# A change to a kernel

A Trainium2 kernel in raw Bass. Each change is traced through the code before it is run; then its result is given, and at the end why.

## The inputs

From the reference program:

~~~python
kernel_name = 'mk_gnn_resnorm_d4_gnn_r16_b4ee9a'
~~~

The reference program's inputs, by name, type and shape:

~~~text
x: float32 [6250, 128]
src: int32 [200000]
dst: int32 [200000]
edge_attr_3: float32 [200000, 3]
edge_weight1: float32 [200000, 1]
L0_gnn_t_emb: float32 [128]
L0_gnn_g1: float32 [128]
L0_gnn_bn1: float32 [128]
L0_gnn_W1: float32 [128, 128]
L0_gnn_b1: float32 [128]
L0_gnn_Wt1: float32 [128, 128]
L0_gnn_bt1: float32 [128]
L0_gnn_g2: float32 [128]
L0_gnn_bn2: float32 [128]
L0_gnn_W2: float32 [128, 128]
L0_gnn_b2: float32 [128]
L0_gnn_Wt2: float32 [128, 128]
L0_gnn_bt2: float32 [128]
L1_gnn_W: float32 [128, 128]
L1_gnn_att_src: float32 [4, 32]
L1_gnn_att_dst: float32 [4, 32]
L1_gnn_bias: float32 [128]
L2_gnn_Wq: float32 [128, 128]
L2_gnn_bq: float32 [128]
L2_gnn_Wk: float32 [128, 128]
L2_gnn_bk: float32 [128]
L2_gnn_Wv: float32 [128, 128]
L2_gnn_bv: float32 [128]
L2_gnn_We1: float32 [128, 1]
L2_gnn_be1: float32 [128]
L2_gnn_We2: float32 [8, 128]
L2_gnn_be2: float32 [8]
L2_gnn_Wo: float32 [128, 128]
L2_gnn_bo: float32 [128]
L2_gnn_ln_g: float32 [128]
L2_gnn_ln_b: float32 [128]
L3_gnn_W_msg: float32 [256, 128]
L3_gnn_b_msg: float32 [128]
L3_gnn_W_upd: float32 [256, 128]
L3_gnn_b_upd: float32 [128]
~~~

## The kernel

This version passes the check below. Parts that the changes do not touch are left out, as marked.

~~~python
import itertools
import math
from contextlib import ExitStack
import concourse.bass as bass
from concourse import mybir
F32 = mybir.dt.float32
BF16 = mybir.dt.bfloat16
I32 = mybir.dt.int32
ALU = mybir.AluOpType
ACT = mybir.ActivationFunctionType
AX = mybir.AxisListType
P = 128
N = 6250
C = 128
E = 200000
# ... lines 16 to 20 left out
EP = 125
EC = E // EP
G = 2
# ... lines 24 to 29 left out
BODY = 16
HALF = BODY // 2
QUARTER = BODY // 4
QUARTERS = BODY // QUARTER
GB = BODY // G
# ... lines 35 to 37 left out
T = NG * G
IT = T // BODY
# ... lines 40 to 44 left out
assert NB % BC == 0 and EP * EC == E and EC % BODY == 0 and T % P == 0
# ... lines 46 to 54 left out
class Link:
    def __init__(self, sem):
        self.sem, self.base, self.n, self.turn, self.per = sem, 0, 0, 0, 0
    def loop(self, turn, per):
        self.base += self.n
        self.turn, self.per, self.n = turn, per, 0
    def end(self, turns):
        assert self.n == self.per, (self.n, self.per)
        self.base += turns * self.per
        self.turn, self.per, self.n = 0, 0, 0
    def __call__(self, eng, ins):
        ins.then_inc(self.sem, 1)
        self.n += 1
        eng.wait_ge(self.sem, self.turn * self.per + self.base + self.n)
class Bufs:
    pass
def allocate(nc, ctx, a, out):
# ... lines 72 to 82 left out
    k.sem = phase_sem
# ... lines 84 to 94 left out
    k.ramp = sb("ramp", [P, P])
# ... lines 96 to 107 left out
    k.wide = k.acc[:, 0:BODY * 2 * C].rearrange("p (m c) -> p m c", c=2 * C)
    k.maxa = sb("maxa", [P, NB * H1])
    k.idx = sb("idx", [P, T + BODY], I32)
    k.loc = sb("loc", [P, T + G])
    k.cut = sb("cut", [P, T])
    k.block_of = {"dst": sb("block_dst", [1, NG + 1], I32), "src": sb("block_src", [1, NG + 1], I32)}
    k.big = sb("big", [P, T * H2])
    sizes = (BODY * A2, BODY * P, 2 * G * P, 4 * G * C)
    room = sb("room", [P, sum(sizes)])
    ends = [sum(sizes[:m + 1]) for m in range(4)]
    k.gat = room[:, 0:ends[0]].rearrange("p (m c) -> p m c", c=A2)
# ... lines 119 to 122 left out
    k.stage = sb("stage", [P, BODY], I32)
# ... lines 124 to 127 left out
    k.psum = [k.psum_pair[i // 2][:, i % 2 * 512:(i % 2 + 1) * 512] for i in range(8)]
    k.w = {n: sb("m_" + n, [P, C]) for n in MATS}
    k.top = {n: sb("t_" + n, [P, C]) for n in HALVES}
    k.bot = {n: sb("b_" + n, [P, C]) for n in HALVES}
    k.v = {n: sb("v_" + n, [P, C]) for n in VECS + ATTS}
    k.be2 = sb("be2", [P, H2])
    k.temb = sb("temb", [P, 1])
    k.be1 = sb("be1", [P, 1])
# ... lines 136 to 145 stand in the diff
    k.raw_s, k.raw_d = k.acc[0:EP, 0:EC].bitcast(I32), k.acc[0:EP, EC:2 * EC].bitcast(I32)
    k.shifted = k.acc[0:EP, 2 * EC:3 * EC].bitcast(I32)
    k.scan, k.posf = k.acc[0:EP, 3 * EC:4 * EC], k.acc[0:EP, 0:EC]
    lasting = lambda name: ctx.enter_context(nc.semaphore(name))
    k.gathered = [lasting(f"gathered{i}") for i in range(BODY)]
    k.gathered_base = 0
    k.const = lasting("const")
    k.passed = lasting("passed")
    return k
def load_phase(nc, k):
# ... lines 156 to 159 left out
    with nc.Block() as block:
        @block.sync
        def _(sp):
            count = [0]
            def load(dst, src):
                sp.dma_start(dst, src).then_inc(loaded, 16)
                count[0] += 16
            load(k.raw_s, a["src"].rearrange("(p c) -> p c", p=EP))
            load(k.raw_d, a["dst"].rearrange("(p c) -> p c", p=EP))
            load(k.w_f, a["edge_weight1"].rearrange("(p c) o -> p (c o)", p=EP))
# ... lines 170 to 185 left out
        def _(act):
            act.wait_ge(filled, 2)
            half = P * T // 2 // P
            rows = k.by_src_dram.rearrange("(p s r) f -> p s (r f)", p=P, s=2)
            for s in range(2):
                act.dma_start(rows[:, s, :], pattern[:, 0:half * 4]).then_inc(zero_done, 16)
            rows = k.by_dst_dram.rearrange("(p s r) f -> p s (r f)", p=P, s=2)
            for s in range(2):
                act.dma_start(rows[:, s, :], pattern[:, half * 4:half * 6]).then_inc(zero_done, 16)
            act.wait_ge(zero_done, 64)
        @block.gpsimd
        def _(pool):
            pool.iota(k.ramp_i[:, :], pattern=[[1, P]], base=0, channel_multiplier=0).then_inc(iotas, 1)
            pool.iota(k.idx[:, 0:NG], pattern=[[1, NG]], base=0, channel_multiplier=0).then_inc(iotas, 1)
            pool.iota(k.row_i[:, :], pattern=[[1, 1]], base=0, channel_multiplier=1).then_inc(iotas, 1)
        @block.vector
        def _(dve):
            half = P * T // 2 // P
            link(dve, dve.memset(pattern[:, 0:half * 6], 0.0))
            p4 = pattern[:, 0:half * 4].rearrange("p (r f) -> p r f", f=4)
            p2 = pattern[:, half * 4:half * 6].rearrange("p (r f) -> p r f", f=2)
            dve.memset(p4[:, :, 1:2], PAD).then_inc(filled, 1)
            dve.memset(p2[:, :, 1:2], PAD).then_inc(filled, 1)
            dve.memset(k.ones[:, :], 1.0)
            dve.wait_ge(iotas, 3)
            dve.tensor_copy(k.loc[:, 0:NG], k.idx[:, 0:NG])
            link(dve, dve.tensor_copy(k.ramp[:, :], k.ramp_i[:, :]))
            link(dve, dve.tensor_copy(k.row[:, :], k.row_i[:, :]))
            dve.tensor_scalar(k.ident[:, :], k.ramp[:, :], k.row[:, 0:1], None, ALU.is_equal)
            dve.tensor_scalar(k.below[:, :], k.ramp[:, :], k.row[:, 0:1], None, ALU.is_gt)
            dve.tensor_scalar(k.upto[:, :], k.ramp[:, :], k.row[:, 0:1], None, ALU.is_ge).then_inc(k.const, 1)
def fields_phase(nc, k):
    link = Link(k.sem("field_step"))
# ... lines 219 to 225 stand in the diff
                link(dve, dve.tensor_scalar(k.shifted, raw, P - 1, None, ALU.bitwise_and))
                link(dve, dve.tensor_copy(loc, k.shifted))
class Rank:
    def __init__(self, k, key):
        self.k, self.key = k, key
        self.counted, self.summed, self.rounded, self.ended, self.compared, self.tabled, self.tabled_read, \
            self.picked, self.merged = (k.sem(f"{key}_{s}") for s in (
                "counted", "summed", "rounded", "ended", "compared", "tabled", "tabled_read", "picked", "merged"))
        self.link = Link(k.sem(key + "_step"))
        self.spans = [(lo, min(lo + 512, EC)) for lo in range(0, EC, 512)]
        self.cnt = k.tmp[:, 0:NB]
        self.col_i, self.col = k.st[0:NB, 0, 0:1].bitcast(I32), k.st[0:NB, 0, 1:2]
        self.group = k.loc[0:NB, 0:NG]
        self.past = k.cut[0:NB, 0:NG]
    def tensor(self, pe):
        k, ps, cnt = self.k, self.k.psum, self.cnt
        pe.wait_ge(self.counted, 1)
        pe.matmul(ps[0][:, 0:NB], k.ones[0:EP, :], cnt[0:EP, :], start=True, stop=True)
        pe.matmul(ps[1][0:EP, 0:NB], k.below[0:EP, 0:EP], cnt[0:EP, :], start=True, stop=True)
        pe.matmul(ps[2][0:NB, 0:1], cnt[0:EP, :], k.ones[0:EP, 0:1], start=True, stop=True)\
# ... lines 246 to 253 left out
        def add(rows, start, stop):
            for m, (lo, up) in enumerate(self.spans):
                last = pe.matmul(ps[m][0:EP, 0:up - lo], k.ident[0:EP, 0:EP], rows[:, lo:up], start=start,
# ... lines 257 to 259 left out
        with pe.Fori(0, NB) as b:
# ... lines 261 to 263 left out
    def vector(self, dve):
        k, ps, link, cnt = self.k, self.k.psum, self.link, self.cnt
        hi = {"src": k.shi, "dst": k.dhi}[self.key]
# ... lines 267 to 270 left out
        with dve.Fori(0, NB) as b:
            link.loop(b, 1)
            link(dve, dve.tensor_scalar(k.mask, hi, k.ramp[0:EP, bass.ds(b, 1)], 0.0, ALU.is_equal,
                                        ALU.add, accum_out=cnt[0:EP, bass.ds(b, 1)]))
        link.end(NB)
        dve.sem_inc(self.counted, 1)
# ... lines 277 to 280 left out
        link(dve, dve.tensor_tensor_scan(pre[0:EP, :], tot[0:EP, :], k.zeros[:, 0:NB], 0.0, ALU.add, ALU.add))
        link(dve, dve.tensor_tensor(pre[0:EP, :], pre[0:EP, :], tot[0:EP, :], ALU.subtract))
        link(dve, dve.scalar_tensor_tensor(k.offs[0:EP, :], pre[0:EP, :], float(GE), ps[1][0:EP, 0:NB],
# ... lines 284 to 291 left out
        table = k.block_of[self.key]
# ... lines 293 to 296 left out
        with dve.Fori(0, NB) as b:
            link.loop(b, 2)
            link(dve, dve.tensor_scalar(k.mask, hi, k.ramp[0:EP, bass.ds(b, 1)], None, ALU.is_equal))
            link(dve, dve.tensor_tensor_scan(k.scan, k.mask, k.zeros, k.offs[0:EP, bass.ds(b, 1)],
                                             ALU.add, ALU.add))
            dve.wait_ge(self.merged, b + 1)
            dve.tensor_tensor(k.posf, k.scan, k.mask, ALU.mult).then_inc(self.picked, 1)
            dve.wait_ge(self.picked, b + 1)
        link.end(NB)
        dve.wait_ge(self.merged, NB + 2)
        for m, (lo, up) in enumerate(self.spans):
            link(dve, dve.tensor_copy(k.posf[:, lo:up], ps[m][0:EP, 0:up - lo]))
        slot = k.pos[self.key]
        link(dve, dve.tensor_scalar(slot, k.posf, -1.0, None, ALU.add))
        link(dve, dve.tensor_scalar(k.shifted, slot, 7, None, ALU.arith_shift_right))
        link(dve, dve.tensor_copy(k.scan, k.shifted))
        link(dve, dve.tensor_scalar(k.shifted, slot, P - 1, None, ALU.bitwise_and))
# ... lines 314 to 349 stand in the diff
        self.hot, self.taken, self.zeroed, self.summed = (k.sem("deg_" + n) for n in (
            "hot", "taken", "zeroed", "summed"))
        self.link = Link(k.sem("deg_step"))
        self.lo = k.wk[:, 0:G * C].bitcast(BF16).rearrange("p (r c) -> p r c", r=4)
        self.hi = k.wk[:, G * C:2 * G * C].bitcast(BF16).rearrange("p (r c) -> p r c", r=4)
        self.none = k.wk[:, 2 * G * C:3 * G * C].bitcast(BF16)[0:EP, 0:P]
        self.dest = k.psum[7][:, 0:NB]
    def vector(self, dve):
        k = self.k
        dve.memset(self.none, 0.0).then_inc(self.zeroed, 1)
# ... lines 360 to 366 stand in the diff
        dve.wait_ge(self.summed, 1)
        self.link(dve, dve.tensor_copy(k.deg[:, :], self.dest))
    def tensor(self, pe):
        pe.wait_ge(self.zeroed, 1)
        pe.matmul(self.dest, self.none, self.none[:, 0:NB], start=True, stop=False, skip_group_check=True)\
            .then_inc(self.taken, 4)
        with pe.Fori(0, EC // 4) as i:
            for r in range(4):
                pe.wait_ge(self.hot, i * 8 + 2 * (r + 1))
                pe.matmul(self.dest, self.lo[0:EP, r, :], self.hi[0:EP, r, 0:NB], start=False, stop=False,
# ... lines 377 to 379 left out
def rank_phase(nc, k):
    rank = Rank(k, "src")
# ... lines 382 to 384 left out
        def _(pe):
            pe.transpose(k.psum[7][:, 0:H2], k.we2[:, :], k.ident[0:H2, 0:H2]).then_inc(turned, 1)
            rank.tensor(pe)
        @block.vector
        def _(dve):
            dve.wait_ge(turned, 1)
            dve.tensor_copy(k.we2t[:, :], k.psum[7][:, 0:H2])
            rank.vector(dve)
def first_scatter_phase(nc, k):
    scatter, rank, degree = Scatter(k, "src"), Rank(k, "dst"), Degree(k)
    with nc.Block() as block:
# ... lines 396 to 409 stand in the diff
            degree.tensor(pe)
        @block.vector
        def _(dve):
            rank.vector(dve)
            degree.vector(dve)
def second_scatter_phase(nc, k):
    scatter = Scatter(k, "dst")
    loaded, turned, copied, rowed, halved, sined = (k.sem("cut_" + s) for s in (
# ... lines 418 to 421 left out
    rec = k.acc[:, 0:T * 4].rearrange("p (t f) -> p t f", f=4)
    w, hh = k.big[:, 0:T], k.big[:, T:2 * T]
    W = 4
    S = BODY // W
    wrow = k.acc[0:1, 0:2 * BODY * P].rearrange("o (r c) -> o r c", r=2)
    hid = k.acc[:, 2 * BODY * P:2 * BODY * P + 2 * W * P].rearrange("p (r c) -> p r c", r=2)
    bank, mix = (k.psum[2], k.psum[3]), (k.psum[4], k.psum[5])
    with nc.Block() as block:
        @block.gpsimd
        def _(pool):
            scatter.gpsimd(pool)
        @block.sync
        def _(sp):
            sp.dma_start(rec, k.by_src_dram.rearrange("(p t) f -> p t f", p=P)).then_inc(loaded, 16)
            for m in range(T // P):
                sp.wait_ge(copied, m + 1)
                sp.dma_start(k.w_rows_dram[m * P:(m + 1) * P, :], k.wk[:, m % 4 * P:(m % 4 + 1) * P])\
                    .then_inc(rowed, 16)
                sp.wait_ge(rowed, 16 * (m + 1))
            link_done = 10
            sp.wait_ge(link.sem, link_done)
            def fetch(i, r):
                sp.dma_start(wrow[:, r, :], k.w_rows_dram[bass.ds(i * BODY, BODY), :]
                             .rearrange("(o t) q -> o (t q)", o=1)).then_inc(fetched[r], 16)
            fetch(0, 0)
            fetch(1, 1)
            with sp.Fori(1, IT // 2) as i:
                for r in range(2):
                    sp.wait_ge(outer, i * (2 * S) + (r - 1) * S)
                    fetch(i * 2 + r, r)
        @block.tensor
        def _(pe):
            pe.wait_ge(loaded, 16)
            for m in range(T // P):
                if m >= 2:
                    pe.wait_ge(copied, m - 1)
                pe.transpose(k.psum[m % 2][:, 0:P], rec[:, m * P:(m + 1) * P, 2], k.ident[:, :])\
                    .then_inc(turned, 1)
            def body(i, first):
                for n in range(2 * S):
                    r, q = n // S, n % 2
                    if n % S == 0:
                        pe.wait_ge(fetched[r], i * 16 + 16)
                    if not first or n >= 2:
                        pe.wait_ge(hidden, i * (2 * S) + n - 1)
                    pe.matmul(bank[q][:, :], k.we1[:, :], wrow[:, r, n % S * W * P:(n % S + 1) * W * P],
                              start=True, stop=True).then_inc(outer, 1)
                    if not first or n >= 1:
                        mix_step(i, n - 1, first)
            def mix_step(i, n, first):
                pe.wait_ge(hidden, i * (2 * S) + n + 1)
                if not first or n >= 2:
                    pe.wait_ge(added, i * (2 * S) + n - 1)
                for t in range(W):
                    last = pe.matmul(mix[n % 2][:, t * H2:(t + 1) * H2], hid[:, n % 2, t * P:(t + 1) * P],
                                     k.we2t[:, :], start=True, stop=True)
                last.then_inc(mixed, 1)
            body(0, True)
            with pe.Fori(1, IT // 2) as i:
                body(i, False)
# ... lines 482 to 489 stand in the diff
                act.wait_ge(outer, i * (2 * S) + n + 1)
                if not first or n >= 2:
# ... lines 492 to 508 stand in the diff
            link(dve, dve.tensor_scalar(w, rec[:, :, 2], 0.5 / CUTOFF, None, ALU.mult))
            link(dve, dve.tensor_scalar(hh, w, ROUND, -ROUND, ALU.add, ALU.add))
            link(dve, dve.tensor_tensor(w, w, hh, ALU.subtract))
            link(dve, dve.tensor_scalar(hh, w, -1.0, None, ALU.mult))
            link(dve, dve.tensor_tensor(w, w, hh, ALU.max))
            link(dve, dve.tensor_scalar(w, w, -2.0 * math.pi, 0.5 * math.pi, ALU.mult, ALU.add))
            dve.tensor_scalar(w, w, 1.5707963, -1.5707963, ALU.min, ALU.max).then_inc(halved, 1)
            neg = k.loc[:, 0:T]
            link(dve, dve.tensor_scalar(neg, rec[:, :, 1], float(P), NEG, ALU.is_ge, ALU.mult))
            dve.wait_ge(sined, 1)
            link(dve, dve.tensor_scalar(w, w, 0.5, 0.5, ALU.mult, ALU.add))
            link(dve, dve.scalar_tensor_tensor(k.cut[:, :], rec[:, :, 2], CUTOFF, w, ALU.is_lt, ALU.mult))
# ... lines 521 to 527 left out
            dve.sem_inc(link.sem, 1)
            b2 = k.be2[:, :].unsqueeze(1).to_broadcast([P, W, H2])
            with dve.Fori(0, IT // 2) as i:
                for n in range(2 * S):
                    dve.wait_ge(mixed, i * (2 * S) + n + 1)
                    dve.tensor_tensor(
                        k.big[:, bass.ds((i * (2 * S) + n) * (W * H2), W * H2)]
# ... lines 535 to 538 left out
            lg = k.big[:, :].rearrange("p (t h) -> p t h", h=H2)
            dve.tensor_tensor(lg, lg, neg.unsqueeze(2).to_broadcast([P, T, H2]), ALU.add)
def prepare_phase(nc, k):
# ... lines 542 to 544 left out
    turn = ("L2_gnn_Wq", "L2_gnn_Wk", "L2_gnn_Wv", "L2_gnn_Wo")
    temb_rep = k.wk[:, 0:C]
    x_clear, x_loaded = k.sem("x_clear"), k.sem("x_loaded")
    with nc.Block() as block:
        @block.sync
        def _(sp):
            sp.dma_start(k.x[:, 0:NB - 1, :], k.a["x"][0:(NB - 1) * P, :].rearrange("(b p) c -> p b c", p=P))\
                .then_inc(x_loaded, 16)
            sp.wait_ge(x_clear, 1)
            sp.dma_start(k.x[0:REM, NB - 1, :], k.a["x"][(NB - 1) * P:N, :]).then_inc(x_loaded, 16)
            sp.wait_ge(x_loaded, 32)
        @block.tensor
        def _(pe):
            for m, n in enumerate(turn):
                last = pe.transpose(k.psum[0][:, m * C:(m + 1) * C], k.w[n][:, :], k.ident[:, :])
            last.then_inc(turned, 1)
            pe.wait_ge(spread, 1)
            pe.matmul(k.psum[2][:, 0:C], temb_rep, k.w["L0_gnn_Wt1"][:, :], start=True, stop=True)
            pe.matmul(k.psum[2][:, C:2 * C], temb_rep, k.w["L0_gnn_Wt2"][:, :], start=True, stop=True)\
                .then_inc(summed, 1)
        @block.scalar
        def _(act):
            act.wait_ge(plus_one, 1)
            act.activation(k.dinv[:, :], k.dinv[:, :], ACT.Sqrt).then_inc(rooted, 1)
        @block.vector
        def _(dve):
            dve.memset(k.x[:, NB - 1, :], 0.0).then_inc(x_clear, 1)
            dve.tensor_scalar(k.dinv[:, :], k.deg[:, :], 1.0, None, ALU.add).then_inc(plus_one, 1)
            dve.tensor_scalar(temb_rep, k.ones[:, :], k.temb[:, 0:1], None, ALU.mult).then_inc(spread, 1)
            dve.wait_ge(turned, 1)
            for m, n in enumerate(turn):
                dve.tensor_copy(k.w[n][:, :], k.psum[0][:, m * C:(m + 1) * C])
            dve.wait_ge(rooted, 1)
            link(dve, dve.reciprocal(k.dinv[:, :], k.dinv[:, :]))
            dve.wait_ge(summed, 1)
            for m, (b, bt) in enumerate((("L0_gnn_b1", "L0_gnn_bt1"), ("L0_gnn_b2", "L0_gnn_bt2"))):
                link(dve, dve.tensor_tensor(k.v[b][:, :], k.v[b][:, :], k.v[bt][:, :], ALU.add))
                link(dve, dve.tensor_tensor(k.v[b][:, :], k.v[b][:, :], k.psum[2][:, m * C:(m + 1) * C],
                                            ALU.add))
def lists_phase(nc, k, which):
    loaded = k.sem("lists_loaded")
    full = {"dst": 2, "src": 4}[which]
    source = {"dst": k.by_dst_dram, "src": k.by_src_dram}[which]
    rec = k.acc[:, 0:T * full].rearrange("p (t f) -> p t f", f=full)
    with nc.Block() as block:
        @block.sync
        def _(sp):
            sp.dma_start(rec, source.rearrange("(p t) f -> p t f", p=P)).then_inc(loaded, 16)
        @block.vector
        def _(dve):
            dve.wait_ge(loaded, 16)
            dve.tensor_copy(k.idx[:, 0:T], rec[:, :, 0])
            dve.memset(k.idx[:, T:T + BODY], 0)
            dve.tensor_copy(k.loc[:, 0:T], rec[:, :, 1])
            dve.memset(k.loc[:, T:T + G], PAD)
def pass_phase(nc, k, name, which, table, row, kind):
    n = name + "_"
    staged, hot, turned, copied, looked, scored, weighed, ready, ready_too, matched, reduced, added = (
        k.sem(n + s) for s in ("staged", "hot", "turned", "copied", "looked", "scored", "weighed", "ready",
# ... lines 604 to 608 left out
    from_lists = kind in ("value", "gat")
    if not from_lists:
        k.gathered_base += 16 * IT
    keeps = {"logit": (k.value_rows_dram, C, 2 * C), "max": (k.head_rows_dram, 0, A1)}.get(kind)
    kept_rows, kept_width = {"value": (k.value_rows_dram, C), "gat": (k.head_rows_dram, A1)}.get(kind, (None, 0))
    kept = [k.sem(f"{n}kept{q}") for q in range(QUARTERS)]
    loaded = [k.sem(f"{n}loaded{q}") for q in range(QUARTERS)]
    far = k.wide if kind == "logit" else k.gat
    width = {"sum": C, "gat": A1, "value": A2, "max": 0, "logit": 0}[kind]
    looks = {"gat": 2 * H1, "logit": C}.get(kind, 0)
    near = {"gat": k.nodev[:, :, :].rearrange("p b c -> p (b c)"),
# ... lines 620 to 628 left out
    def turns(eng, stages):
        for j in range(GB):
            for lag, stage in stages:
                if j >= lag:
                    stage(j - lag, 0, j - lag)
        with eng.Fori(1, IT) as i:
            for j in range(GB):
                for lag, stage in stages:
                    stage(i * GB + j - lag, i, j - lag)
        for j in range(max(lag for lag, _ in stages)):
            for lag, stage in stages:
                if j < lag:
                    stage(NG + j - lag, IT, j - lag)
# ... lines 642 to 644 left out
    def arrived(eng, i, j):
# ... lines 646 to 648 left out
        for t in range(G):
            eng.wait_ge(k.gathered[(G * j + t) % BODY], i * 16 + base + (16 if j >= 0 else 0))
# ... lines 651 to 653 left out
    with nc.Block() as block:
        def load_quarter(sp, i, q):
            columns = bass.ds((i * BODY + q * QUARTER) * kept_width, QUARTER * kept_width)
            sp.dma_start(k.gat[:, q * QUARTER:(q + 1) * QUARTER, 0:kept_width],
                         kept_rows[:, columns].rearrange("p (m c) -> p m c", c=kept_width))\
                .then_inc(loaded[q], 16)
        if from_lists:
            @block.sync
            def _(sp):
                for q in range(QUARTERS):
                    load_quarter(sp, 0, q)
                with sp.Fori(1, IT) as i:
                    for q in range(QUARTERS):
                        sp.wait_ge(matched, i * GB + (q + 1) * (QUARTER // G) - GB)
                        load_quarter(sp, i, q)
        if keeps:
            rows, lo, up = keeps
            @block.sync
            def _(sp):
                with sp.Fori(0, IT) as i:
                    for q in range(QUARTERS):
                        for m in range(q * QUARTER, (q + 1) * QUARTER):
                            sp.wait_ge(k.gathered[m], i * 16 + base + 16)
                        columns = bass.ds((i * BODY + q * QUARTER) * (up - lo), QUARTER * (up - lo))
                        sp.dma_start(rows[:, columns].rearrange("p (m c) -> p m c", c=up - lo),
                                     far[:, q * QUARTER:(q + 1) * QUARTER, lo:up]).then_inc(kept[q], 16)
                for q in range(QUARTERS):
                    sp.wait_ge(kept[q], IT * 16)
        @block.gpsimd
        def _(pool):
            def message(g, i, j):
                arrived(pool, i, j)
                pool.wait_ge(weighed, g + 1)
                rows = k.gat[:, ring(j):ring(j) + G, 0:C].rearrange("p t (h c) -> p t h c", h=H2)
                wts = k.gat[:, ring(j):ring(j) + G, C:C + H2].unsqueeze(3).to_broadcast([P, G, H2, D2])
                pool.tensor_tensor(rows, rows, wts, ALU.mult).then_inc(ready, 1)
            if kind == "value":
                turns(pool, [(0, message)])
                return
            if from_lists:
                return
            with pool.Fori(0, IT) as i:
                for q in range(QUARTERS):
                    pool.wait_ge(staged, i * QUARTERS + q + 1)
                    pool.sem_inc(k.passed, 1)
                    for m in range(q * QUARTER, (q + 1) * QUARTER):
                        pool.indirect_dma_start(
                            far[:, m, 0:row], None, table,
                            bass.IndirectOffsetOnAxis(k.stage[:, m:m + 1], axis=0)).then_inc(k.gathered[m], 16)
        @block.scalar
        def _(act):
            def stage_indices(g, i, j):
                if j % 2 == 0 or (isinstance(i, int) and i == IT):
# ... lines 707 to 710 left out
                act.activation(k.stage[:, ring(j - 1):ring(j - 1) + QUARTER],
                               k.idx[:, bass.ds(i * BODY + G * (j - 1 + GB), QUARTER)],
                               ACT.Copy).then_inc(staged, 1)
            def turn_hot(g, i, j):
                act.wait_ge(turned, g + 1)
                act.activation(k.hot_t[:, j % 2, :], tb[j % 2][:, 0:G * P], ACT.Copy).then_inc(copied, 1)
            def exp_scores(g, i, j):
                act.wait_ge(scored, g + 1)
                act.activation(k.gat[:, ring(j):ring(j) + G, C:A1], z[:, j % 2, :, :], ACT.Exp).then_inc(weighed, 1)
            def weights(g, i, j):
                wait(act, matched, g + 1 - GB)
                act.activation(k.gat[:, ring(j):ring(j) + G, C:A2],
                               k.big[:, bass.ds((i * BODY + G * j) * H2, G * H2)]
                               .rearrange("p (t h) -> p t h", h=H2), ACT.Copy).then_inc(weighed, 1)
            def diagonals(g, i, j):
                arrived(act, i, j)
                wait(act, matched, g + 1 - MAX_RING)
                for t in range(G):
                    for hd in range(H1):
                        if (t, hd) != (G - 1, H1 - 1):
                            last = act.activation(diag[:, j % MAX_RING, t, hd, :], k.ident[:, :], ACT.Copy,
                                                  scale=k.gat[:, ring(j) + t, C + hd:C + hd + 1])
                last.then_inc(ready, 1)
            for q in range(0 if from_lists else QUARTERS):
                act.activation(k.stage[:, q * QUARTER:(q + 1) * QUARTER],
                               k.idx[:, q * QUARTER:(q + 1) * QUARTER], ACT.Copy).then_inc(staged, 1)
            turns(act, {"sum": [(2, stage_indices)],
                        "max": [(0, diagonals), (3, stage_indices)],
                        "gat": [(3, exp_scores), (0, turn_hot)],
# ... lines 740 to 742 left out
        def _(pe):
            def turn(g, i, j):
# ... lines 745 to 750 left out
            def look(g, i, j):
                b = pe.value_load(blocks[0:1, bass.ds(g, 1)], min_val=0, max_val=NB - 1)
                pe.wait_ge(copied, g + 1)
                wait(pe, scored, g - 1)
                for t in range(G):
                    last = pe.matmul(vb[j % 2][:, t * looks:(t + 1) * looks],
                                     k.hot_t[:, j % 2, t * P:(t + 1) * P], near[:, bass.ds(b * looks, looks)],
                                     start=True, stop=True)
                last.then_inc(looked, 1)
            def multiply(g, i, j):
# ... lines 761 to 771 left out
                for t in range(G):
# ... lines 773 to 776 left out
                    else:
                        last = pe.matmul(agg[j % SUM_RING][:, 0:width], oh, k.gat[:, ring(j) + t, 0:width],
                                         start=(t == 0), stop=(t == G - 1))
                last.then_inc(matched, 1)
            turns(pe, {"gat": [(5, multiply), (2, look), (0, turn)],
                       "logit": [(2, look), (0, turn)],
                       "value": [(1, multiply)]}.get(kind, [(0, multiply)]))
        @block.vector
        def _(dve):
            def make_hot(g, i, j):
                for t in range(G):
                    last = dve.tensor_scalar(k.oneh[:, ring(j) + t, :], k.ramp[:, :],
                                             k.loc[:, bass.ds(i * BODY + G * j + t, 1)], None, ALU.is_equal)
                last.then_inc(hot, 1)
            def add(g, i, j):
                b = dve.value_load(blocks[0:1, bass.ds(g, 1)], min_val=0, max_val=NB - 1)
                dve.wait_ge(matched, g + 1)
                wait(dve, added, g)
                mine = k.acc[:, bass.ds(b * width, width)]
                dve.tensor_tensor(mine, mine, agg[j % SUM_RING][:, 0:width], ALU.add).then_inc(added, 1)
            def diagonal(g, i, j):
                arrived(dve, i, j)
                wait(dve, matched, g + 1 - MAX_RING)
                dve.tensor_scalar(diag[:, j % MAX_RING, G - 1, H1 - 1, :], k.ident[:, :],
                                  k.gat[:, ring(j) + G - 1, A1 - 1:A1], None, ALU.mult).then_inc(ready_too, 1)
# ... lines 802 to 806 left out
            def take_peaks(g, i, j):
                b = dve.value_load(blocks[0:1, bass.ds(g, 1)], min_val=0, max_val=NB - 1)
                dve.wait_ge(reduced, g + 1)
                wait(dve, added, g)
                mine = k.maxa[:, bass.ds(b * H1, H1)]
# ... lines 812 to 814 left out
            def sum_scores(g, i, j):
# ... lines 816 to 818 left out
                dve.tensor_tensor(sums, k.gat[:, ring(j):ring(j) + G, C:A1], endpoint_values(j)[:, :, 0:H1],
# ... lines 820 to 831 left out
            def message(g, i, j):
                dve.wait_ge(weighed, g + 1)
                rows = k.gat[:, ring(j):ring(j) + G, 0:C].rearrange("p t (h c) -> p t h c", h=H1)
                wts = k.gat[:, ring(j):ring(j) + G, C:C + H1].unsqueeze(3).to_broadcast([P, G, H1, D1])
# ... lines 836 to 847 left out
            def scale_logits(g, i, j):
                mine = qk[:, j % 2, :]
                dve.wait_ge(scored, g + 1)
                dve.scalar_tensor_tensor(mine, mine, 1.0 / math.sqrt(D2),
                                         k.big[:, bass.ds((i * BODY + G * j) * H2, G * H2)],
                                         ALU.mult, ALU.add).then_inc(scaled, 1)
            def cut_logits(g, i, j):
                dve.wait_ge(scaled, g + 1)
                for t in range(G):
                    at = i * BODY + G * j + t
                    last = dve.tensor_scalar(k.big[:, bass.ds(at * H2, H2)], qk[:, j % 2, t * H2:(t + 1) * H2],
                                             k.cut[:, bass.ds(at, 1)], None, ALU.mult)
# ... lines 860 to 864 left out
            turns(dve, {
                "sum": [(0, make_hot), (2, add)],
                "max": [(2, reduce_peaks), (0, make_hot), (0, diagonal), (2, take_peaks)],
                "gat": [(3, sum_scores), (4, message), (3, lean_scores), (0, make_hot), (3, lower_scores), (6, add),
# ... lines 869 to 872 left out
class Chunk:
# ... lines 874 to 884 left out
    def ask(self, dve, i, n, per):
        dve.wait_ge(self.given, i * per + n)
    def norm(self, dve, i, n, per, src, dst):
        k, link, st = self.k, self.link, self.k.st
        for b in range(BC):
            last = dve.bn_stats(st[:, b, 0:6], src[:, b, :])
        link(dve, last)
        dve.sem_inc(k.passed, 1)
# ... lines 893 to 896 left out
        self.ask(dve, i, n, per)
        link(dve, dve.reciprocal(st[:, :, 10], st[:, :, 9]))
        for b in range(BC):
            last = dve.tensor_scalar(dst[:, b, :], src[:, b, :], st[:, b, 6:7], st[:, b, 10:11],
# ... lines 901 to 904 left out
def by_blocks(tensor, i):
    return tensor[:, bass.ds(i * BC, BC), :]
# ... lines 907 to 910 left out
def dense_phase(nc, k, name, before, after, mats, jobs, stores=()):
    c = Chunk(nc, k, name)
    link = c.link
    with nc.Block() as block:
        @block.vector
        def _(dve):
            with dve.Fori(0, NCH) as i:
                link.loop(i, before.links + after.links)
                before(c, dve, i)
                if mats:
                    dve.wait_ge(c.product, i + 1)
                after(c, dve, i)
            link.end(NCH)
        @block.scalar
        def _(act):
            with act.Fori(0, NCH) as i:
                for n, job in enumerate(jobs):
                    if job == "turn":
                        act.wait_ge(c.turned, i + 1)
                        for bank, lo, up in halves():
                            last = act.activation(c.yt[:, lo:up, :], k.psum[bank][:, 0:(up - lo) * C]
                                                  .rearrange("p (b c) -> p b c", c=C), ACT.Copy)
                        last.then_inc(c.copied, 1)
                    else:
                        m = len([q for q in jobs[:n + 1] if q != "turn"])
                        act.wait_ge(c.asked, i * len([q for q in jobs if q != "turn"]) + m)
                        job(c, act).then_inc(c.given, 1)
        if mats:
            @block.tensor
            def _(pe):
                with pe.Fori(0, NCH) as i:
                    pe.wait_ge(c.rows_ready, i + 1)
                    for bank, lo, up in halves():
                        for b in range(lo, up):
                            last = pe.transpose(k.psum[bank][:, (b - lo) * C:(b - lo + 1) * C], c.y[:, b, :],
                                                k.ident[:, :])
                    last.then_inc(c.turned, 1)
                    pe.wait_ge(c.copied, i + 1)
                    for m, mat in enumerate(mats):
                        for bank, lo, up in halves():
                            for b in range(lo, up):
                                last = pe.matmul(k.psum[2 + 2 * m + bank][:, (b - lo) * C:(b - lo + 1) * C],
                                                 c.yt[:, b, :], mat[:, :], start=True, stop=True)
                    last.then_inc(c.product, 1)
        if stores:
            @block.sync
            def _(sp):
                sp.sem_inc(c.room, 1)
                with sp.Fori(0, NCH) as i:
                    sp.wait_ge(c.to_store, i + 1)
                    for table, rows in stores:
                        sp.dma_start(table.rearrange("(b p) c -> p b c", p=P)[:, bass.ds(i * BC, BC), :], rows(c))\
                            .then_inc(c.stored, 16)
                    sp.wait_ge(c.stored, i * (16 * len(stores)) + 16 * len(stores))
                    sp.sem_inc(c.room, 1)
# ... lines 966 to 977 left out
    before.links = 5
    return before, gcn_out(k)
def gcn_out(k):
    def after(c, dve, i):
# ... lines 982 to 985 left out
        inv = k.dinv[:, bass.ds(i * BC, BC)].unsqueeze(2).to_broadcast([P, BC, C])
        dve.tensor_tensor(c.o, h, inv, ALU.mult).then_inc(c.to_store, 1)
    after.links = 1
    return after
def gcn_sum(k, c, dve, i, bias):
    link = c.link
    inv = k.dinv[:, bass.ds(i * BC, BC)].unsqueeze(2).to_broadcast([P, BC, C])
    link(dve, dve.tensor_tensor(c.s, by_blocks(k.h, i), inv, ALU.mult))
    acc = k.acc[:, bass.ds(i * (BC * C), BC * C)].rearrange("p (b c) -> p b c", c=C)
# ... lines 995 to 1005 left out
    before.links = 8
# ... lines 1007 to 1016 left out
    before.links = 9
# ... lines 1018 to 1025 left out
    after.links = 5
    return before, after
def extreme_phase(nc, k, name, src, width, use):
# ... lines 1029 to 1033 left out
    with nc.Block() as block:
        @block.vector
        def _(dve):
            src(dve, link, part)
            dve.sem_inc(ready, 1)
            dve.wait_ge(turned, 1)
            link(dve, dve.tensor_reduce(top, k.psum[0][0:width, 0:P], AX.X, ALU.max))
            dve.tensor_scalar(diag, k.ident[0:width, 0:width], top, None, ALU.mult).then_inc(diagonal, 1)
            dve.wait_ge(spread, 1)
            link(dve, dve.tensor_copy(k.tmp[:, 0:width], k.psum[1][:, 0:width]))
            use(dve, link)
        @block.tensor
        def _(pe):
            pe.wait_ge(ready, 1)
            pe.transpose(k.psum[0][0:width, 0:P], part, k.ident[:, :]).then_inc(turned, 1)
            pe.wait_ge(diagonal, 1)
            pe.matmul(k.psum[1][:, 0:width], k.ones[0:width, :], diag, start=True, stop=True)\
                .then_inc(spread, 1)
def shift_phase(nc, k):
    stored, to_store, room = k.sem("shift_stored"), k.sem("shift_to_store"), k.sem("shift_room")
    def src(dve, link, part):
# ... lines 1055 to 1061 left out
    extreme_phase(nc, k, "low", src, H1, use)
    with nc.Block() as block:
        @block.sync
        def _(sp):
            rows = k.tab_h_dram.rearrange("(b p) c -> p b c", p=P)
            with nc.allow_non_contiguous_dma(reason="four floats beside each row"):
                sp.dma_start(k.tab_a_dram.rearrange("(b p) c -> p b c", p=P), k.asrc[:, :, :])\
                    .then_inc(stored, 16)
                sp.dma_start(rows[:, :, 0:C], k.h[:, :, :]).then_inc(stored, 16)
                sp.dma_start(rows[:, :, C:A1], k.asrc[:, :, :]).then_inc(stored, 16)
            sp.wait_ge(stored, 48)
# ... lines 1073 to 1085 left out
        def _(dve):
            link(dve, dve.tensor_tensor(maxa, maxa, d, ALU.add))
            leaky(dve, link, m, maxa, tmp)
            link(dve, dve.tensor_tensor(tmp2, k.asrc[:, :, :], d, ALU.add))
            leaky(dve, link, maxa, tmp2, tmp)
            dve.tensor_tensor(maxa, maxa, m, ALU.subtract).then_inc(asked, 1)
        @block.scalar
        def _(act):
            act.wait_ge(asked, 1)
            act.activation(maxa, maxa, ACT.Exp).then_inc(given, 1)
            act.wait_ge(given, 1)
def stage_gat_out(k):
    def tanh_job(c, act):
        return act.activation(c.s, c.s, ACT.Tanh)
    def before(c, dve, i):
        link = c.link
        acc = k.acc[:, bass.ds(i * (BC * A1), BC * A1)].rearrange("p (b c) -> p b c", c=A1)
        own = k.maxa[:, bass.ds(i * (BC * H1), BC * H1)].rearrange("p (b h) -> p b h", h=H1)
# ... lines 1104 to 1118 left out
    before.links = 11
# ... lines 1120 to 1126 left out
    after.links = 2
    return before, after, tanh_job
def softmax_phase(nc, k):
    lg = k.big[:, :].rearrange("p (t h) -> p t h", h=H2)
    def src(dve, link, part):
        link(dve, dve.tensor_reduce(part, k.big[:, :].rearrange("p (t h) -> p h t", h=H2), AX.X, ALU.max))
# ... lines 1133 to 1135 left out
    extreme_phase(nc, k, "top", src, H2, use)
    done = k.sem("exp_done")
    with nc.Block() as block:
        @block.scalar
        def _(act):
            act.activation(k.big[:, :], k.big[:, :], ACT.Exp).then_inc(done, 1)
            act.wait_ge(done, 1)
def stage_attention_out(k):
    def before(c, dve, i):
        link = c.link
        acc = k.acc[:, bass.ds(i * (BC * A2), BC * A2)].rearrange("p (b c) -> p b c", c=A2)
# ... lines 1147 to 1151 left out
    before.links = 2
# ... lines 1153 to 1164 left out
    after.links = 13
    return before, after
def stage_message_mid(k):
    def before(c, dve, i):
        copy(dve, c.y, by_blocks(k.x, i)).then_inc(c.rows_ready, 1)
    before.links = 0
    def after(c, dve, i):
        link = c.link
        link(dve, dve.tensor_tensor(c.s, product(k, 0), c.bc(k.v["L3_gnn_b_msg"][:, :]), ALU.add))
        times = k.deg[:, bass.ds(i * BC, BC)].unsqueeze(2).to_broadcast([P, BC, C])
        link(dve, dve.tensor_tensor(by_blocks(k.h, i), c.s, times, ALU.mult))
        part = k.big[:, bass.ds(i * (BC * C), BC * C)].rearrange("p (b c) -> p b c", c=C)
        link(dve, dve.tensor_tensor(part, product(k, 1), c.bc(k.v["L3_gnn_b_upd"][:, :]), ALU.add))
        link(dve, dve.tensor_tensor(part, part, by_blocks(k.x, i), ALU.add))
    after.links = 4
    return before, after
def stage_message_sum(k):
    def before(c, dve, i):
        acc = k.acc[:, bass.ds(i * (BC * C), BC * C)].rearrange("p (b c) -> p b c", c=C)
        copy(dve, c.y, acc).then_inc(c.rows_ready, 1)
    before.links = 0
    def after(c, dve, i):
        c.link(dve, dve.tensor_tensor(by_blocks(k.h, i), by_blocks(k.h, i), product(k, 0), ALU.add))
    after.links = 1
    return before, after
def stage_message_out(k):
    def before(c, dve, i):
        copy(dve, c.y, by_blocks(k.h, i)).then_inc(c.rows_ready, 1)
    before.links = 0
    def after(c, dve, i):
        link = c.link
        part = k.big[:, bass.ds(i * (BC * C), BC * C)].rearrange("p (b c) -> p b c", c=C)
        link(dve, dve.tensor_tensor(c.s, part, product(k, 0), ALU.add))
        c.norm(dve, i, 1, 1, c.s, by_blocks(k.x, i))
    after.links = 5
# ... lines 1200 to 1204 left out
        def _(sp):
            sp.dma_start(k.out[0:(NB - 1) * P, :].rearrange("(b p) c -> p b c", p=P), k.x[:, 0:NB - 1, :])\
                .then_inc(stored, 16)
            sp.dma_start(k.out[(NB - 1) * P:N, :], k.x[0:REM, NB - 1, :]).then_inc(stored, 16)
            sp.wait_ge(stored, 32)
def build(nc, a, out):
    with ExitStack() as ctx:
# ... lines 1212 to 1223 left out
        run(lists_phase, "dst")
        run(dense_phase, "gcn_in", *stage_gcn_in(k), [k.w["L0_gnn_W1"]], [sqrt_job, "turn"],
            [(k.tab_dram, lambda c: c.o)])
        run(pass_phase, "gcn1", "dst", k.tab_dram, C, "sum")
        run(dense_phase, "gcn_mid", *stage_gcn_mid(k), [k.w["L0_gnn_W2"]], [silu_job, sqrt_job, "turn"],
            [(k.tab_dram, lambda c: c.o)])
        run(pass_phase, "gcn2", "dst", k.tab_dram, C, "sum")
        run(dense_phase, "gcn_out", *stage_gcn_out(k), [k.w["L1_gnn_W"]], [silu_job, sqrt_job, "turn"])
        run(shift_phase)
        run(pass_phase, "gat_max", "dst", k.tab_h_dram, A1, "max")
        run(gat_maximum_phase)
        run(pass_phase, "gat", "dst", None, A1, "gat")
        before, after, tanh_job = stage_gat_out(k)
        run(dense_phase, "gat_out", before, after, [k.w[n] for n in ("L2_gnn_Wq", "L2_gnn_Wk", "L2_gnn_Wv")],
            [tanh_job, sqrt_job, "turn"], [(k.tab_kv_dram[:, 0:C], lambda c: c.o), (k.tab_kv_dram[:, C:2 * C], lambda c: c.s)])
        run(lists_phase, "src")
        run(pass_phase, "logit", "src", k.tab_kv_dram, 2 * C, "logit")
        run(softmax_phase)
        run(pass_phase, "value", "src", None, C, "value")
        run(dense_phase, "att_out", *stage_attention_out(k), [k.w["L2_gnn_Wo"]], ["turn", sqrt_job, sqrt_job],
            [(k.tab_dram, lambda c: c.o)])
        run(lists_phase, "dst")
        run(dense_phase, "msg_mid", *stage_message_mid(k), [k.bot["L3_gnn_W_msg"], k.top["L3_gnn_W_upd"]],
            ["turn"])
        run(pass_phase, "msg", "dst", k.tab_dram, C, "sum")
        run(dense_phase, "msg_sum", *stage_message_sum(k), [k.top["L3_gnn_W_msg"]], ["turn"])
        run(dense_phase, "msg_out", *stage_message_out(k), [k.bot["L3_gnn_W_upd"]], ["turn", sqrt_job])
        run(store_phase)
INPUTS = ("x", "src", "dst", "edge_weight1") + MATS + HALVES + VECS + ATTS + (
# ... lines 1253 to 1266 left out
~~~

## The check

Each version is built for the chip and then run in the instruction-level simulator with its race detector on. The run must end, and the outputs must be finite and agree with the reference within bounds. A version can fail by a data race, a semaphore race, a deadlock, NaN or inf, wrong values, a read of memory that it has not written, or a refusal by the build. The simulator fills memory that was never written with NaN and refuses most reads of bytes that still belong to an earlier tile.

## Change 1, to the kernel above

~~~diff
--- before.py
+++ after.py
@@ -136,10 +136,11 @@
     k.we1 = sb("we1", [1, P])
     k.we2 = sb("we2", [H2, P])
     k.we2t = sb("we2t", [P, H2])
-    f = [k.big[0:EP, i * EC:(i + 1) * EC] for i in range(6)]
-    k.dst_f, k.w_f, k.sloc, k.shi, k.dhi, k.mask = f
+    k.src_rec = k.big[0:EP, 0:4 * EC].rearrange("p (t f) -> p t f", f=4)
+    k.shi, k.dhi, k.mask = (k.big[0:EP, i * EC:(i + 1) * EC] for i in range(4, 7))
     xx = k.x[:, :, :].rearrange("p b c -> p (b c)")
-    k.src_f, k.dloc = xx[0:EP, 0:EC], xx[0:EP, EC:2 * EC]
+    k.dst_rec = xx[0:EP, 0:2 * EC].rearrange("p (t f) -> p t f", f=2)
+    k.w_f = xx[0:EP, 2 * EC:3 * EC]
     hh = k.h[:, :, :].rearrange("p b c -> p (b c)")
     k.zeros = hh[0:EP, 0:EC]
     k.pos = {"src": hh[0:EP, EC:2 * EC].bitcast(I32), "dst": hh[0:EP, 2 * EC:3 * EC].bitcast(I32)}
@@ -219,7 +220,10 @@
     with nc.Block() as block:
         @block.vector
         def _(dve):
-            for raw, full, loc, hi in ((k.raw_s, k.src_f, k.sloc, k.shi), (k.raw_d, k.dst_f, k.dloc, k.dhi)):
+            dve.tensor_copy(k.src_rec[:, :, 2], k.w_f)
+            dve.memset(k.src_rec[:, :, 3], 0.0)
+            for raw, full, loc, hi in ((k.raw_s, k.dst_rec[:, :, 0], k.src_rec[:, :, 1], k.shi),
+                                       (k.raw_d, k.src_rec[:, :, 0], k.dst_rec[:, :, 1], k.dhi)):
                 dve.tensor_copy(full, raw)
                 link(dve, dve.tensor_scalar(k.shifted, raw, 7, None, ALU.arith_shift_right))
                 link(dve, dve.tensor_copy(hi, k.shifted))
@@ -314,36 +318,21 @@
         link(dve, dve.tensor_copy(k.posf, k.shifted))
         link(dve, dve.scalar_tensor_tensor(slot, k.posf, float(T), k.scan, ALU.mult, ALU.add))
 class Scatter:
+    AHEAD = 16
     def __init__(self, k, key):
         self.k = k
-        self.staged, self.scattered = k.sem("staged"), [k.sem(f"scattered{h}") for h in range(2)]
-        self.fields = {"src": (k.dst_f, k.sloc, k.w_f), "dst": (k.src_f, k.dloc)}[key]
+        self.scattered = k.sem("scattered")
         self.target = {"src": k.by_src_dram, "dst": k.by_dst_dram}[key]
-        self.rec = k.gat[:, :, 0:len(self.fields) + len(self.fields) % 2]
+        self.rec = {"src": k.src_rec, "dst": k.dst_rec}[key]
         self.slots = k.pos[key]
-        self.per = len(self.fields) + 1
-    def clear(self, act):
-        if len(self.fields) % 2:
-            act.activation(self.rec[0:EP, :, len(self.fields)], self.fields[0][:, 0:BODY], ACT.Copy)
-    def stage(self, act, i, h, first=False):
-        if not first:
-            act.wait_ge(self.scattered[h], i * (16 * HALF))
-        at, to = bass.ds(i * BODY + h * HALF, HALF), slice(h * HALF, (h + 1) * HALF)
-        act.activation(self.k.stage[0:EP, to], self.slots[:, at], ACT.Copy).then_inc(self.staged, 1)
-        for m, field in enumerate(self.fields):
-            act.activation(self.rec[0:EP, to, m], field[:, at], ACT.Copy).then_inc(self.staged, 1)
     def gpsimd(self, pool):
-        k, turns = self.k, EC // BODY
-        with pool.Fori(0, turns) as i:
-            for h in range(2):
-                pool.wait_ge(self.staged, i * (2 * self.per) + self.per * (h + 1))
-                pool.sem_inc(k.passed, 1)
-                for m in range(h * HALF, (h + 1) * HALF):
-                    pool.indirect_dma_start(
-                        self.target, bass.IndirectOffsetOnAxis(k.stage[0:EP, m:m + 1], axis=0),
-                        self.rec[0:EP, m, :], None).then_inc(self.scattered[h], 16)
-        for h in range(2):
-            pool.wait_ge(self.scattered[h], turns * 16 * HALF)
+        for t in range(EC):
+            if t % HALF == 0 and t > self.AHEAD:
+                pool.wait_ge(self.scattered, (t - self.AHEAD) * 16)
+            pool.indirect_dma_start(
+                self.target, bass.IndirectOffsetOnAxis(self.slots[:, t:t + 1], axis=0),
+                self.rec[:, t, :], None).then_inc(self.scattered, 16)
+        pool.wait_ge(self.scattered, EC * 16)
 class Degree:
     def __init__(self, k):
         self.k = k
@@ -360,7 +349,7 @@
         with dve.Fori(0, EC // 4) as i:
             for r in range(4):
                 dve.wait_ge(self.taken, i * 4 + r + 1)
-                dve.tensor_scalar(self.lo[0:EP, r, :], k.ramp[0:EP, :], k.dloc[:, bass.ds(i * 4 + r, 1)], None,
+                dve.tensor_scalar(self.lo[0:EP, r, :], k.ramp[0:EP, :], k.dst_rec[:, bass.ds(i * 4 + r, 1), 1], None,
                                   ALU.is_equal).then_inc(self.hot, 1)
                 dve.tensor_scalar(self.hi[0:EP, r, 0:NB], k.ramp[0:EP, 0:NB], k.dhi[:, bass.ds(i * 4 + r, 1)],
                                   None, ALU.is_equal).then_inc(self.hot, 1)
@@ -396,14 +385,6 @@
         @block.gpsimd
         def _(pool):
             scatter.gpsimd(pool)
-        @block.scalar
-        def _(act):
-            scatter.clear(act)
-            for h in range(2):
-                scatter.stage(act, 0, h, first=True)
-            with act.Fori(1, EC // BODY) as i:
-                for h in range(2):
-                    scatter.stage(act, i, h)
         @block.tensor
         def _(pe):
             rank.tensor(pe)
@@ -482,8 +463,6 @@
             mix_step(IT // 2 - 1, 2 * S - 1, False)
         @block.scalar
         def _(act):
-            for h in range(2):
-                scatter.stage(act, 0, h, first=True)
             act.wait_ge(halved, 1)
             act.activation(w, w, ACT.Sin).then_inc(sined, 1)
             def silu(i, n, first):
@@ -492,17 +471,12 @@
                     act.wait_ge(mixed, i * (2 * S) + n - 1)
                 act.activation(hid[:, n % 2, :], bank[n % 2][:, :], ACT.Silu, bias=k.be1[:, 0:1])\
                     .then_inc(hidden, 1)
-            def body(i, first, stage=True):
+            def body(i, first):
                 for n in range(2 * S):
                     silu(i, n, first)
-                    if n % 2 and stage and not (first and n < 4):
-                        scatter.stage(act, i * 2 + n // 4, n // 2 % 2)
             body(0, True)
-            turns = EC // BODY // 2
-            with act.Fori(1, turns) as i:
+            with act.Fori(1, IT // 2) as i:
                 body(i, False)
-            with act.Fori(turns, IT // 2) as i:
-                body(i, False, stage=False)
         @block.vector
         def _(dve):
             dve.wait_ge(loaded, 16)
~~~

### Trace

1. The diff, hunk by hunk.
 a) `allocate`: `src_rec` is `big[0:EP, 0:4*EC]`; `shi`, `dhi`, `mask` move to slices 4 to 6 of `big`; `dst_rec` is `xx[0:EP, 0:2*EC]`; `w_f` moves to `xx` slice 2. `dst_f`, `sloc`, `src_f`, `dloc` go.
 b) `fields_phase`: two new writes fill columns 2 and 3 of `src_rec`; the loop writes columns 0 and 1 of both records.
 c) `Scatter`: `staged`, `clear` and `stage` go. One semaphore `scattered` replaces two. The pool issues 1600 unrolled scatters straight from `slots` and `rec`.
 d) `Degree`: the scalar operand becomes `k.dst_rec[:, bass.ds(...), 1]`.
 e) First scatter phase: the scalar block goes.
 f) Second scatter phase: the staging calls go, and two scalar loops merge into `act.Fori(1, IT // 2)`.

2. Space. EC = 200000 / 125 = 1600. `big` now needs 7 * 1600 = 11200 columns, and the old six slices needed 9600. Does it fit? NG*G = T must hold 200000 edges over 128 partitions, so T is at least 1563 and, being a multiple of 128, at least 1664. The old layout fits, so H2 is at least 6 at T = 1664; since heads split C = 128, H2 = 8 gives 13312. N = 6250 needs NB = 49, so `xx` has 6272 columns and 4800 are used. Both views fit with no new allocation.

3. Overlaps in `big`. `src_rec` covers 0 to 6399, `shi` 6400 to 7999, `dhi` 8000 to 9599, `mask` 9600 to 11199. In the first scatter phase the pool's DMAs read `src_rec`, while `Rank(k, "dst")` writes `mask`, `scan`, `posf` and `shifted`; the last three are in `acc`. `mask` is clear of the record. `Rank` writes `k.pos["dst"]`, columns 3200 to 4799 of `hh`; the scatter reads `k.pos["src"]`, columns 1600 to 3199. These are disjoint.

4. Overlaps in the second phase. The vector engine writes `w` and `hh` over `big[:, 0:2*T]`, and logits over `big`, which destroys `src_rec`. Is it still being read? The first phase's pool ends with `pool.wait_ge(self.scattered, EC * 16)` = 25600, the total of 1600 DMAs, so every such read has finished. The second scatter reads `dst_rec` in `x` and `pos["dst"]` in `h`; the printed second phase writes neither.

5. Does moving `w_f` to `x` collide in the load phase? `load(k.w_f, ...)` runs beside the memset and DMA reads of `pattern`, 4992 columns wide. The line defining `pattern` is left out, so an overlap with `x` cannot be confirmed or excluded. The question remains open and carries limited weight.

6. Records. The old `fields` for "src" were `(dst_f, sloc, w_f)` plus a filler, and for "dst" `(src_f, dloc)`. Now `raw_s` fills `dst_rec[:, :, 0]` and its low bits fill `src_rec[:, :, 1]`; `raw_d` fills the other two. Column 2 takes `w_f`, and column 3 is zero. All four columns have a writer before the first scatter, and the contents of columns 0 to 2 match. `shifted` still passes through `link` before each read.

7. `Degree` takes a [125, 1] scalar from column 1 of row i*4+r. For i = 0 it reads rows 0 to 3, and for i = 399 rows 1596 to 1599. It is fp32 in SBUF beginning at partition 0, like `ramp`, and a pointer scalar is one value per partition. This is legal and in range.

8. Scalar loop. The removed stages carried waits only on `scattered`. The `silu` waits on `outer` and `mixed` stay. `body(0)` then i = 1 to IT//2 - 1 covers the same turns as the two old loops. No count changes.

9. The new throttle: `if t % HALF == 0 and t > self.AHEAD: pool.wait_ge(self.scattered, (t - self.AHEAD) * 16)`. With HALF = 8 and AHEAD = 16, t = 0, 8 and 16 have no wait. At t = 24 the pool waits for 128 after issuing DMAs 0 to 23, which can contribute 24 * 16 = 384. At t = 800 it waits for 12544, with 12800 issued. At t = 1592 it waits for 25216, with 25472 issued. It always terminates, since enough increments are already issued.

10. Which increments meet 128 at t = 24? The intended ones are those of DMAs 0 to 7, but DMAs 8 to 23 increment the same semaphore and nothing holds them back. The Trainium skill's DMA page says that a DMA's engines finish independently, that with two DMAs in flight on one semaphore a wait can pass before the earlier has landed because the later fills the count, and asks for one semaphore per in-flight slot. So the wait at t = 24 can be met by different mixtures of 24 DMAs, and every later throttle by the last 16 plus stragglers.

11. Is that closed because no data depends on the throttle? Nothing rewrites `slots` or `rec` in the phase, so an early passage corrupts nothing and no data race follows. That does not make the wait determinate: its count is reached by increments that are not ordered with it. The removed code was different. `scattered[h]` was waited on at `i * (16 * HALF)`, exactly the total issued on that half, since the next eight were issued only after staging, which followed that wait. The printed waits elsewhere have the same form: `gathered[m]` has one DMA per slot, and `rowed`, `zero_done` and `stored` wait for totals. The new throttle is the only partial wait on a shared DMA semaphore in the printed lines.

12. The last wait, 25600, equals the total and is sound. The waits from t = 24 on are not, and they occur on every schedule.

13. Weighing. Layout, records, loop counts and operands close. The hidden `pattern` line leaves a lesser possibility of a data race. The throttle on the shared `scattered` semaphore is the clearest fault: at t = 24 a wait for 128 faces 384 possible increments. The likely first failure is a semaphore race, reported in the first scatter phase; a pass would require the detector to treat the DMAs of one queue as finishing in order.

Verdict before the run: it fails with a semaphore race (chance of passing: 30 in 100).

### Result

The version failed with a semaphore race.

~~~text
SemaphoreRace: Pool (I-436) waits for semaphore $118 scattered_17 >= 128, which can be met by Pool (I-364) (incremented it to 16), Pool (I-367) (incremented it to 32), Pool (I-370) (incremented it to 48), Pool (I-373) (incremented it to 64), Pool (I-376) (incremented it to 80), Pool (I-379) (incremented it to 96), Pool (I-382) (incremented it to 112), Pool (I-385) (incremented it to 128) and also by Pool (I-412) (incremented it to 272), Pool (I-415) (incremented it to 288), Pool (I-418) (incremented it to 304), Pool (I-421) (incremented it to 320), Pool (I-424) (incremented it to 336), Pool (I-427) (incremented it to 352), Pool (I-430) (incremented it to 368), Pool (I-433) (incremented it to 384): on hardware the wait may pass after either.
~~~

## Trying a fix

Step 10 found this fault. `I-436` is the throttle at t = 24: its 128 is meant to count `I-364` to `I-385`, t = 0 to 7, yet `I-412` to `I-433`, t = 16 to 23, raise the same `scattered` and are ordered after neither.

~~~diff
--- before.py
+++ after.py
@@ -322,5 +322,5 @@
     def __init__(self, k, key):
         self.k = k
-        self.scattered = k.sem("scattered")
+        self.scattered = [k.sem(f"scattered{h}") for h in range(2)]
         self.target = {"src": k.by_src_dram, "dst": k.by_dst_dram}[key]
         self.rec = {"src": k.src_rec, "dst": k.dst_rec}[key]
@@ -328,10 +328,12 @@
     def gpsimd(self, pool):
         for t in range(EC):
-            if t % HALF == 0 and t > self.AHEAD:
-                pool.wait_ge(self.scattered, (t - self.AHEAD) * 16)
+            done = self.scattered[t // HALF % 2]
+            if t % HALF == 0 and t >= self.AHEAD:
+                pool.wait_ge(done, t // self.AHEAD * HALF * 16)
             pool.indirect_dma_start(
                 self.target, bass.IndirectOffsetOnAxis(self.slots[:, t:t + 1], axis=0),
-                self.rec[:, t, :], None).then_inc(self.scattered, 16)
-        pool.wait_ge(self.scattered, EC * 16)
+                self.rec[:, t, :], None).then_inc(done, 16)
+        for done in self.scattered:
+            pool.wait_ge(done, EC // 2 * 16)
 class Degree:
     def __init__(self, k):
~~~

Groups of eight alternate between two semaphores, and each wait asks for all that was issued on its own: 128 at t = 16 and 24, 256 at t = 32 and 40, and 12800 each at the end. Later increments follow the wait. At most 16 scatters are in flight, as before the change. The left-out `pattern` line and the longer pool stream remain risks, but the load phase precedes the reported race, so a pass is likely. Chance of passing: 85 in 100.

The patched version passed the check.

The pass confirms that full totals per half cure the fault in the simulator; the patched version was not run on a chip. The layout and `Degree` hunks passed only together with it. The failing version could have 24 scatters outstanding, while the new waits, from t = 16 on, cap them at 16, as the old staging did. The printed lines show no other place to mend.

## Why change 1 failed

The rule comes from the Trainium skill's DMA page: DMAs in flight on one semaphore finish independently, so a partial count does not say which have landed. An uncounted increment is safe only if ordered after the wait or after the increments that the wait counted. The old halves were protected because each waited for everything issued on that half.

On a chip the throttle could pass early, but no printed line rewrites `slots` or `rec` in the phase and the failing version's final 25600 is a full total, so no data harm is visible. Whether descriptor-ring room depends on the throttle is not settled; not run.

The trace in hindsight. Steps 9 and 10 decided it, and step 11 correctly separated the fault from a data race and named what protected the old code. Step 5 rested on the left-out `pattern` line and step 2 on an inferred H2; the patched version keeps that layout, so the simulator found no fault there.

To carry over. When a change unrolls DMAs onto one shared semaphore with a throttle, compare each wait value with the total issued on that semaphore by then. If more has been issued, the wait does not identify which DMAs finished, unless the extra increments are ordered after the ones it counts.
